# A change to a kernel

A Trainium2 kernel in Tile. Each change is traced through the code before it is run; then its result is given, and at the end why.

## The inputs

From the reference program:

~~~python
kernel_name = 'mk_conv_preact_d4_conv_nchw256_f1c7cb'
~~~

The reference program's inputs, by name, type and shape:

~~~text
x: float32 [4, 256, 56, 56]
L0_conv_reduce_w: float32 [64, 256]
L0_conv_reduce_b: float32 [64]
L0_conv_span_w: float32 [784, 64]
L0_conv_span_b: float32 [784]
L1_conv_w1: float32 [256, 256, 3, 3]
L1_conv_g1: float32 [256]
L1_conv_b1: float32 [256]
L1_conv_rm1: float32 [256]
L1_conv_rv1: float32 [256]
L1_conv_w2: float32 [256, 256, 3, 3]
L1_conv_g2: float32 [256]
L1_conv_b2: float32 [256]
L1_conv_rm2: float32 [256]
L1_conv_rv2: float32 [256]
L2_conv_w1: float32 [64, 256]
L2_conv_bn1_gamma: float32 [64]
L2_conv_bn1_beta: float32 [64]
L2_conv_bn1_mean: float32 [64]
L2_conv_bn1_var: float32 [64]
L2_conv_w2: float32 [784, 64]
L2_conv_b2: float32 [784]
L2_conv_bn2_gamma: float32 [256]
L2_conv_bn2_beta: float32 [256]
L2_conv_bn2_mean: float32 [256]
L2_conv_bn2_var: float32 [256]
L3_conv_W: float32 [256, 256]
L3_conv_b: float32 [256]
~~~

## The kernel

This version passes the check below. Parts that the changes do not touch are left out, as marked.

~~~python
from contextlib import ExitStack
import numpy as np
import concourse.bass as bass
import concourse.tile as tile
from concourse import mybir
from concourse._compat import with_exitstack
from concourse.masks import make_identity
F32 = mybir.dt.float32
AF = mybir.ActivationFunctionType
ALU = mybir.AluOpType
PSUM = bass.MemoryType.PSUM
DRAM = bass.MemoryType.DRAM
P = 128
B, C, H, W = 4, 256, 56, 56
NB = C // P
HW = H * W
PAD = 3
HP, WP = H + 2 * PAD, W + 2 * PAD
R = 64
G, GC = 16, 16
GB = P // GC
KK = 7
CR = 8
NCHUNK = H // CR
GN_EPS = 1e-5
BN_EPS = 1e-5
TY, TX = 3, 8
QY, QX = TY + KK - 1, TX + KK - 1
Q = QY * QX
NTY, NTX = -(-H // TY), W // TX
NT = NTY * NTX
TP = TY * TX
NSB = 7
HS = NSB * QY
ZF = (TY - 1) * QX + TX - 1
ZN = ZF + Q
PB = 3
ROWS_H = 9
NH = -(-H // ROWS_H)
O_PARTS = ((4, (0, 5), 5, 30), (2, (10,), 9, 26))
NXW = 3
WT, WPOS = W // 4, 6
CV_ROWS = 20
C1_ROWS = [(0, 20), (20, 38), (38, 56)]
C2_ROWS = [(0, 16), (16, 36), (36, 56)]
ST_ROWS = 4
(L1_G1, L1_B1, L1_M1, L1_V1, L1_G2, L1_B2, L1_M2, L1_V2, L2_G, L2_B, L2_M, L2_V, L3_B) = range(13)
(L0_RB, L2_G1, L2_B1, L2_M1, L2_V1) = range(5)
def run(g):
    for _ in g:
        pass
# ... lines 52 to 71 left out
):
    nc = tc.nc
    const = ctx.enter_context(tc.tile_pool(name="const", bufs=1))
    small = ctx.enter_context(tc.tile_pool(name="small", bufs=3))
    dram = ctx.enter_context(tc.tile_pool(name="dram", bufs=1, space=DRAM))
    arena = ctx.enter_context(tc.tile_pool(name="arena", bufs=1))
    def new_block():
        return arena.tile([P, HW], F32, name="xs", bufs=3)
    def new_h():
        return arena.tile([P, NT * TP], F32, name="hp")
    xv = x.rearrange("b (cb p) h w -> b cb p (h w)", p=P)
    ov = out.rearrange("b (cb p) h w -> b cb p (h w)", p=P)
    def stage(n):
        return [
            [dram.tile([P, HW], F32, name=f"x{n}_{b}_{cb}") for cb in range(NB)] for b in range(B)
        ]
    src = [[[xv[b, cb] for cb in range(NB)] for b in range(B)], stage(1), stage(2), stage(3)]
    z2_dram = dram.tile([P, G // 2, ZN], F32, name="z2_dram")
    zb2_dram = dram.tile([Q, G, TP], F32, name="zb2_dram")
    m_dram = [[dram.tile([NCHUNK, CR * W], F32, name=f"m{b}_{cb}") for cb in range(NB)] for b in range(B)]
    sf_dram = [dram.tile([NCHUNK, CR * W], F32, name=f"sf{b}") for b in range(B)]
    gavg_sb = const.tile([P, P], F32, name="gavg_sb")
    nc.scalar.dma_start(gavg_sb, gavg)
    ident_sb = const.tile([P, P], F32, name="ident_sb")
    make_identity(nc, ident_sb)
    cp = const.tile([P, NB, 13], F32, name="cp")
    nc.scalar.dma_start(cp, cpar.rearrange("(cb p) n -> p cb n", p=P))
    rp = const.tile([P, 5], F32, name="rp")
    for i in range(2):
        nc.scalar.dma_start(rp[i * R : (i + 1) * R, :], rpar)
    mhalf = const.tile([P, NB], F32, name="mhalf")
    nc.gpsimd.memset(mhalf, -0.5)
    def rsqrt_eps(dst, s, eps):
        nc.vector.tensor_scalar_add(dst, s, eps)
        nc.gpsimd.tensor_tensor(dst, dst, mhalf[:, : dst.shape[1]], ALU.pow)
    def by_channel(i):
        return cp[:, :, i]
    def by_row(i):
        return rp[:, i : i + 1]
    bn = {}
    def batch_norms():
        folds = (
            ("1", by_channel, L1_G1, L1_B1, L1_M1, L1_V1, NB),
            ("2", by_channel, L1_G2, L1_B2, L1_M2, L1_V2, NB),
            ("4", by_channel, L2_G, L2_B, L2_M, L2_V, NB),
            ("3", by_row, L2_G1, L2_B1, L2_M1, L2_V1, 1),
        )
        for name, par, _, _, _, var, n in folds:
            bn["s" + name] = const.tile([P, n], F32, name=f"bn{name}_s")
            bn["t" + name] = const.tile([P, n], F32, name=f"bn{name}_t")
            rsqrt_eps(bn["s" + name], par(var), BN_EPS)
        yield
        par_of = bn["par"] = {}
        for n in (2, 4):
            par_of[n] = const.tile([P, n], F32, name=f"par{n}_sb")
            nc.vector.tensor_reduce(
                par_of[n],
                ident_sb.rearrange("p (a e i) -> p e a i", e=n, i=GC),
                mybir.AxisListType.XY,
                ALU.add,
            )
            yield
        for i in range(3):
            for name, par, gamma, beta, mean, _, _ in folds:
                s, t = bn["s" + name], bn["t" + name]
                if i == 0:
                    nc.vector.tensor_mul(s, s, par(gamma))
                elif i == 1:
                    nc.vector.tensor_mul(t, par(mean), s)
                else:
                    nc.vector.tensor_sub(t, par(beta), t)
            yield
        s4 = bn["s4"]
        bn["s4"] = {}
        for n in (2, 4):
            bn["s4"][n] = const.tile([P, n, NB], F32, name=f"s4_{n}")
            for i in range(n):
                nc.vector.tensor_scalar_mul(bn["s4"][n][:, i, :], s4, par_of[n][:, i : i + 1])
            yield
    norm_sb = const.tile([P, 4, B, 2, NB], F32, name="norm_sb")
    norms = [[[norm_sb[:, i, b, k, :] for k in range(2)] for b in range(B)] for i in range(4)]
    def new_sums(n, pool, bufs=2):
        return pool.tile([P, n, 6], F32, name="st", bufs=bufs)
    def norm_steps(st, one_bank, layer, b, cb):
        rstd, shift = (t[:, cb : cb + 1] for t in norms[layer][b])
        mv = small.tile([P, 2], F32, name="mv")
        nc.vector.bn_aggr(mv, st)
        yield
        ps = one_bank()
        nc.tensor.matmul(ps[:, 0:1], gavg_sb, mv[:, 0:1], start=True, stop=True)
        yield
        gm = small.tile([P, 1], F32, name="gm")
        nc.vector.tensor_copy(gm, ps[:, 0:1])
        d = small.tile([P, 1], F32, name="d")
        nc.vector.tensor_sub(d, mv[:, 0:1], gm)
        nc.vector.tensor_mul(d, d, d)
        nc.vector.tensor_add(d, d, mv[:, 1:2])
        yield
        ps = one_bank()
        nc.tensor.matmul(ps[:, 0:1], gavg_sb, d, start=True, stop=True)
        yield
        rsqrt_eps(rstd, ps[:, 0:1], GN_EPS)
        yield
        nc.vector.scalar_tensor_tensor(shift, gm, -1.0, rstd, ALU.mult, ALU.mult)
        yield
    def mark():
        return len(nc.cur_bb.bb.instructions)
    def in_order(since):
        last = {}
        for i in nc.cur_bb.bb.instructions[since:]:
            if i.engine in last:
                tc.add_manual_dep(
                    i,
                    last[i.engine].name,
                    mybir.DependencyInfo(mybir.DependencyClass.NoSync, mybir.DependencyReason.DATA),
                    reason="program order",
                )
            last[i.engine] = i
    def field(t):
        return t[:, ZF : ZF + KK * QX].rearrange("p (y x) -> p y x", x=QX)[:, :, :KK]
    def load_block(dst, block, parts=(NCHUNK,)):
        j = 0
        for n in parts:
            at = slice(j * CR * W, (j + n) * CR * W)
            nc.sync.dma_start(dst[:, at], block[:, at])
            j += n
    def involution_layer(layer, xin, xout, red, span, sb, xs_of, ahead=None, pending=None):
        with ExitStack() as es:
            wpool = es.enter_context(tc.tile_pool(name="iw", bufs=1))
            big = es.enter_context(tc.tile_pool(name="ibig", bufs=1))
            work = es.enter_context(tc.tile_pool(name="iwork", bufs=2))
            banks = es.enter_context(tc.tile_pool(name="banks", bufs=4, space=PSUM))
            def two_banks():
                return banks.tile([P, 2, 512], F32, name="ps")
            def one_bank():
                return two_banks()[:, 0, :]
            def warm(n, by):
                ps = one_bank()
                for _ in range(n):
                    nc.tensor.matmul(ps[:, :P], ident_sb, by, start=True, stop=True)
            def load(b, cb, parts=(NCHUNK,)):
                xs_of[b, cb] = new_block()
                load_block(xs_of[b, cb], xin[b][cb], parts)
            since = mark()
            if layer == 0:
                load(0, 0, (4, 3))
                load(0, 1, (2, 2, 2, 1))
                nc.scalar.copy(norm_sb[:, 3, B - 1, 1, :], mhalf)
            red_sb = wpool.tile([P, NB, 2, R], F32, name="red_sb")
            def load_red():
                for i in range(2):
                    eng = nc.gpsimd if layer == 0 else nc.scalar
                    eng.dma_start(red_sb[:, :, i], red.rearrange("(cb p) r -> p cb r", p=P))
            if layer == 2:
                load_red()
            z_sb = wpool.tile([P, G // 2, ZN], F32, name="z_sb")
            zb_sb = wpool.tile([Q, G, TP], F32, name="zb_sb")
            def make_tables(z_sb, zb_sb, span, sb, scratch, eng, parts):
                n = NB * KK * KK * GB
                taps = scratch[:, :n].rearrange("p (cb k g) -> p cb k g", cb=NB, g=GB)
                for i in range(2):
                    for cb in range(NB):
                        eng.dma_start(taps[i * R : (i + 1) * R, cb], span[cb * R : (cb + 1) * R])
                bias_g = scratch[:, n : n + KK * KK].rearrange("p (y x) -> p y x", y=KK)
                bias_f = scratch[:, n + KK * KK : n + KK * KK + ZN]
                nc.gpsimd.memset(z_sb, 0.0)
                nc.gpsimd.memset(bias_f, 0.0)
                for i in range(2):
                    eng.dma_start(
                        bias_g[i * R : i * R + G].rearrange("g y x -> g (y x)"),
                        sb.rearrange("(g i) k -> g i k", i=GC)[:, 0, :],
                    )
                yield
                for i in range(2):
                    half = slice(i * R, (i + 1) * R)
                    for cb in range(NB):
                        m = GB // 2
                        for gp in range(m):
                            nc.scalar.copy(
                                field(z_sb[half, cb * m + gp, :]),
                                taps[half, cb, :, 2 * gp + i].rearrange("p (y x) -> p y x", x=KK),
                            )
                            yield
                for i in range(2):
                    half = slice(i * R, i * R + G)
                    nc.scalar.copy(field(bias_f[half]), bias_g[half])
                yield
                n = TP // parts
                zb = zb_sb.rearrange("q g (k i) -> q i k g", i=2)
                for p0 in range(0, TP, n):
                    pair = two_banks()
                    for p in range(p0, p0 + n):
                        k, i = divmod(p - p0, 2)
                        half = slice(i * R, i * R + G)
                        z0 = ZF - p // TX * QX - p % TX
                        nc.tensor.matmul(
                            pair[:Q, i, k * G : (k + 1) * G],
                            bias_f[half, z0 : z0 + Q],
                            ident_sb[half, half],
                            start=True,
                            stop=True,
                        )
                    nc.scalar.copy(
                        zb[:, :, p0 // 2 : (p0 + n) // 2],
                        pair[:Q, :, : n // 2 * G].rearrange("q i (k g) -> q i k g", g=G),
                    )
                    yield
            def sums(b, cb):
                st = new_sums(NCHUNK, work, 3)
                sums_of[b, cb] = st
                for j in range(NCHUNK):
                    nc.vector.bn_stats(st[:, j, :], xs_of[b, cb][:, j * CR * W : (j + 1) * CR * W])
                    yield
            sums_of = {}
# ... lines 286 to 288 left out
            strip_sb = wpool.tile([P, HS, QX], F32, name="strip_sb")
# ... lines 290 to 310 left out
            def window(ty):
                k, j = divmod(ty, TY)
                return (0, NSB, 2 * NSB - 1)[j] + k
            def next_windows():
# ... lines 315 to 317 left out
                xw = work.tile([Q, NTY, P], F32, name="xw", bufs=NXW)
# ... lines 319 to 331 left out
            def bottleneck(b):
                rstd, shift = norms[layer][b]
                redn = work.tile([P, NB, 2, R], F32, name="redn", bufs=1)
# ... lines 335 to 349 left out
                hb = small.tile([P, 1], F32, name="hb")
# ... lines 351 to 357 left out
                for j in range(0, NH, 2):
# ... lines 359 to 375 left out
                    for i, m in enumerate(halves):
                        rows = min(ROWS_H, H - (j + i) * ROWS_H)
                        a0, n = (j + i) * ROWS_H // TY, -(-rows // TY)
                        for py in range(min(rows, TY)):
                            dst = hp[m, py, :, a0 : a0 + n, :]
                            if layer == 0:
                                nc.scalar.activation(dst, s[m, py, :, :n, :], AF.Identity, bias=hb[m])
                            else:
                                nc.scalar.activation(
                                    dst, s[m, py, :, :n, :], AF.Relu, bias=hb[m], scale=bn["s3"][m]
                                )
                        if len(halves) > 1:
# ... lines 388 to 390 left out
            def begin():
                steps = lambda g, n: [next(g) for _ in range(n)]
                tables = make_tables(z_sb, zb_sb, span, sb, new_block(), nc.gpsimd, 1)
                next(tables)
                load_red()
                hp = new_h().rearrange("p (y x a t) -> p y x a t", y=TY, x=TX, t=NTX)
                nc.gpsimd.memset(strip_sb, 0.0)
                nc.gpsimd.memset(hp[:, TY - 1, :, NTY - 1, :], 0.0)
                h_of[0] = hp
                folds = batch_norms()
                sums0, sums1 = sums(0, 0), sums(0, 1)
                redn = work.tile([P, NB, 2, R], F32, name="redn", bufs=1)
                rstd, shift = norms[0][0]
                next(folds)
                steps(tables, 17)
                warm(8, xs_of[0, 0][:, :P])
                steps(sums0, NCHUNK)
                norm = norm_of(0, 0, 0, sums_of[0, 0])
                steps(norm, 2)
                next(folds)
                steps(norm, 1)
                warm(2, ident_sb)
                steps(norm, 1)
                steps(folds, 2)
                steps(norm, 1)
                steps(sums1, 2)
                steps(norm, 1)
                nc.vector.tensor_scalar_mul(redn[:, 0], red_sb[:, 0], rstd[:, 0:1])
                steps(sums1, NCHUNK - 2)
                next(tables)
                warm(8, ident_sb)
                pairs = [two_banks() for _ in range(4)]
                bank = pairs[3][:, 1, :]
                norm = norm_steps(sums_of[0, 1], lambda: bank, 0, 0, 1)
                def products(j, ci):
                    y0 = j * ROWS_H
                    rows = min(ROWS_H, H - y0)
                    nc.tensor.matmul(
                        pairs[j // 2][:, j % 2, : rows * W],
                        redn[:, ci].rearrange("p i r -> p (i r)"),
                        xs_of[0, ci][:, y0 * W : (y0 + rows) * W],
                        start=(ci == 0),
                        stop=(ci == NB - 1),
                    )
                for j in range(NH):
                    products(j, 0)
                steps(norm, 2)
                next(folds)
                steps(norm, 2)
                next(folds)
                steps(norm, 2)
                nc.vector.tensor_scalar_mul(redn[:, 1], red_sb[:, 1], rstd[:, 1:2])
                for ci in range(NB):
                    nc.tensor.matmul(
                        bank[:, 1:2],
                        red_sb[:, ci].rearrange("p i r -> p (i r)"),
# ... lines 447 to 450 left out
                hb = small.tile([P, 1], F32, name="hb")
                nc.vector.tensor_add(hb, bank[:, 1:2], by_row(L0_RB))
                for j in range(NH):
                    products(j, 1)
                    rows = min(ROWS_H, H - j * ROWS_H)
                    a0, n = j * ROWS_H // TY, -(-rows // TY)
                    s = pairs[j // 2][:, j % 2, : ROWS_H * W].rearrange("p (a y t x) -> p y x a t", y=TY, t=NTX, x=TX)
                    for py in range(min(rows, TY)):
                        dst = hp[:, py, :, a0 : a0 + n, :]
                        if (j + py) % 2 == 0:
                            nc.scalar.activation(dst, s[:, py, :, :n, :], AF.Identity, bias=hb)
                        else:
                            nc.vector.tensor_scalar_add(dst, s[:, py, :, :n, :], hb)
                return folds
            def tap_matrices(b, cb, hooks):
                hp = h_of[b]
                kt = big.tile([Q, GB, TP // PB, NT, PB], F32, name="kt")
                for n in range(GB // 2 * TP // PB):
                    gp, pb = divmod(n, TP // PB)
                    ps = two_banks()
                    for k in range(PB):
                        py, px = divmod(pb * PB + k, TX)
                        z0 = ZF - py * QX - px
                        for i in range(2):
                            nc.tensor.matmul(
                                ps[:Q, i, k * NT : (k + 1) * NT],
                                z_sb[i * R : (i + 1) * R, cb * GB // 2 + gp, z0 : z0 + Q],
                                hp[i * R : (i + 1) * R, py, px].rearrange("p a t -> p (a t)"),
                                start=True,
                                stop=True,
                            )
                    g0, p0 = 2 * gp, pb * PB
                    if n % 4 == 1:
                        for i in range(2):
                            for k in range(PB):
                                nc.scalar.activation(
                                    kt[:, g0 + i, pb, :, k],
                                    ps[:Q, i, k * NT : (k + 1) * NT],
                                    AF.Identity,
                                    bias=zb_sb[:, cb * GB + g0 + i, p0 + k : p0 + k + 1],
                                )
                    else:
                        nc.vector.tensor_tensor(
                            kt[:, g0 : g0 + 2, pb],
                            ps[:Q, :, : PB * NT].rearrange("q i (k t) -> q i t k", k=PB),
                            zb_sb[:, cb * GB + g0 : cb * GB + g0 + 2, p0 : p0 + PB]
                            .unsqueeze(2)
                            .to_broadcast([Q, 2, NT, PB]),
                            ALU.add,
                        )
                    for h in hooks.get(n, ()):
                        h()
                return kt
            def apply(b, cb, kt, tx, xw):
                img = xs_of[b, cb].rearrange("p (h w) -> p h w", w=W)
                y0 = 0
                for ng, tys, nty, rows in O_PARTS:
# ... lines 508 to 523 left out
                    un = work.tile([P, 2, O_PARTS[0][3] // 2 * TX], F32, name="un")
# ... lines 525 to 542 left out
            if layer == 2:
                sin_sb = wpool.tile([H, H], F32, name="sin_sb")
                nc.sync.dma_start(sin_sb, cs[:, H:])
                cs2_sb = wpool.tile([P, W], F32, name="cs2_sb")
                nc.sync.dma_start(cs2_sb, cs2)
                cmean = wpool.tile([P, 32], F32, name="cmean")
                nc.gpsimd.memset(cmean, 1.0 / C)
                one = wpool.tile([P, 1], F32, name="one")
                nc.gpsimd.memset(one, 1.0)
                m2_of = [wpool.tile([H, W], F32, name=f"m2_{cb}") for cb in range(NB)]
                half = wpool.tile([P, H], F32, name="half")
                nc.gpsimd.memset(half, 0.0)
                first_of, cf_of = {}, {}
            def gx_tile():
                return work.tile([P, CR * W], F32, name="gx", bufs=3)
            def dead(b, cb, at, n):
                if b < B - 1:
                    return xs_of[b, cb][:, at : at + n]
                if None not in xs_of:
                    xs_of[None] = new_block()
                return xs_of[None][:, at : at + n]
            def channel_mean(b, cb):
                xs = xs_of[b, cb]
                rstd, shift = norms[3][b]
                if cb == 0:
                    first_of[b] = small.tile([P, NB], F32, name="first")
# ... lines 569 to 577 left out
                for k, t in enumerate((rstd, shift)):
                    c = small.tile([P, 32], F32, name=f"mean{k}", bufs=1)
# ... lines 580 to 592 left out
                add = small.tile([P, 1], F32, name="add")
# ... lines 594 to 603 left out
            def gate_factors(b):
# ... lines 605 to 607 left out
                cf = small.tile([P, NB], F32, name="cf")
# ... lines 609 to 642 left out
                scale = small.tile([P, NB], F32, name="gscale")
                bias = small.tile([P, NB], F32, name="gbias")
# ... lines 645 to 649 left out
                sf = small.tile([H, W], F32, name="sf", bufs=1)
# ... lines 651 to 654 left out
            def gate_chunk(b, j, cb):
                rstd, shift = norms[3][b]
                at = slice(j * CR * W, (j + 1) * CR * W)
                if cb == 0:
                    sf_of[b] = work.tile([P, CR * W], F32, name="sfb", bufs=2)
# ... lines 660 to 664 left out
                xn = work.tile([P, CR * W], F32, name="gn", bufs=1)
# ... lines 666 to 675 left out
            def last_ones():
                by = ident_sb[:, : CR * CR]
                for i, axes in enumerate(("p (j r) -> p r j", "p (j r) -> p j r")):
                    last_xn[i] = dead(B - 1, NB - 1, 6 * CR * W + 128 + i * CR, CR)
                    nc.vector.tensor_reduce(last_xn[i], by.rearrange(axes, r=CR), mybir.AxisListType.X, ALU.add)
# ... lines 681 to 733 left out
            def last_gates(b):
                rstd, shift = norms[3][b]
                inv = small.tile([P, 1], F32, name="inv", bufs=1)
                nc.vector.reciprocal(inv, rstd[:, 1:2])
                cfx = small.tile([P, 1], F32, name="cfx", bufs=1)
                nc.vector.tensor_add(cfx, cf_of[b][:, 1:2], inv)
                back = small.tile([P, 1], F32, name="back", bufs=1)
                nc.vector.scalar_tensor_tensor(back, shift[:, 1:2], -1.0, inv, ALU.mult, ALU.mult)
                ps = one_bank()
                nc.tensor.matmul(ps[:H, :W], half, cs2_sb, start=True, stop=True)
                rows = dead(b, NB - 1, 0, CR * W)[:H]
                nc.vector.tensor_tensor(
                    rows.rearrange("y (r w) -> y r w", r=CR),
                    ps[:H, :W].unsqueeze(1).to_broadcast([H, CR, W]),
                    last_xn[0][:H].unsqueeze(2).to_broadcast([H, CR, W]),
                    ALU.mult,
                )
                for j in range(NCHUNK):
                    at = slice(j * CR * W, (j + 1) * CR * W)
                    sf = one_bank()[:, : CR * W]
                    nc.tensor.matmul(sf, last_xn[1][:H, j : j + 1].to_broadcast([H, P]), rows, start=True, stop=True)
                    for cb in range(NB):
                        xs, xn = xs_of[b, cb][:, at], last_xn[j, cb]
                        f = cfx if cb == 1 else cf_of[b][:, cb : cb + 1]
                        nc.vector.scalar_tensor_tensor(xn, sf, f, xn, ALU.add, ALU.mult)
                        if cb == 0:
                            nc.gpsimd.tensor_tensor(xs, xs, xn, ALU.add)
                            nc.gpsimd.dma_start(ov[b, cb][:, at], xs)
                        else:
                            nc.scalar.activation(xs, xn, AF.Identity, bias=back)
                            nc.sync.dma_start(ov[b, cb][:, at], xs)
            def step(g):
                return lambda: next(g, None)
            def place(hooks, g, at):
                for n in at:
                    hooks.setdefault(n, []).append(step(g))
            def norm_of(layer, b, cb, st):
                return norm_steps(st, one_bank, layer, b, cb)
            hooks0 = {}
            if layer == 0:
                place(hooks0, begin(), (2, 5))
            else:
                since = mark()
                nc.sync.dma_start(z_sb, z2_dram)
                nc.sync.dma_start(zb_sb, zb2_dram)
                run(bottleneck(0))
                hooks0[3] = list(pending[0])
            next_strip()
            for i in range(NXW):
                hooks0.setdefault(2 + 5 * i, []).extend((next_windows, next_strip))
            def last_column(sums):
                return lambda: sums(NTX - 1)
            def load_step(b, cb):
                return lambda: load(b, cb)
            chunks, begun = [], [0, 0]
            def advance(i):
                def go():
                    if begun[i] < len(chunks):
                        next(chunks[begun[i]], None)
                        begun[i] += 1
                return go
            next_load, next_gate = (advance(i) for i in range(2))
            def tables2():
                scratch = room["rows"] = new_block()
                n0 = NB * KK * KK * GB + KK * KK + ZN
                z2 = scratch[:, n0 : n0 + G // 2 * ZN].rearrange("p (g z) -> p g z", g=G // 2)
                n0 += G // 2 * ZN
                zb2 = scratch[:Q, n0 : n0 + G * TP].rearrange("p (g t) -> p g t", g=G)
                yield from make_tables(z2, zb2, span2, sb2, scratch, nc.sync, 6)
                nc.sync.dma_start(z2_dram, z2)
                nc.sync.dma_start(zb2_dram, zb2)
                yield
            prev = None
            for u, (b, cb) in enumerate(units):
                hooks = hooks0 if u == 0 else {}
                if prev is not None:
                    pb, pc, st, last_sums = prev
                    hooks.setdefault(1, []).append(last_column(last_sums))
                    place(hooks, norm_of(layer + 1, pb, pc, st), (2, 6, 7, 11, 12, 13))
                    if layer == 2 and u < 3:
                        g = norm_of(2, B - 1, u - 1, pending[1][u - 1])
# ... lines 815 to 826 left out
                if b + 1 < B:
                    n = 16 if layer == 0 else (26, 21)[cb]
                    hooks.setdefault(n, []).append(load_step(b + 1, cb))
                if layer == 0 and cb == 1 and b + 1 < B:
                    place(hooks, norm_of(0, b + 1, 0, sums_of[b + 1, 0]), (15, 19, 20, 24, 25, 26))
                last_image = layer == 0 and b == B - 1
                if last_image and cb == 0:
                    g2 = tables2()
                    place(hooks, g2, (16,))
                elif last_image:
                    place(hooks, g2, (3, 6, 10, 14, 18, 22, 23))
                    hooks.setdefault(28, []).append(ahead[0])
                kt = tap_matrices(b, cb, hooks)
                early = [[] for _ in range(NTX)]
                late = [[] for _ in range(NTX)]
# ... lines 842 to 850 left out
                            def norm_last():
                                yield from norm_of(0, b + 1, 1, sums_of[b + 1, 1])
# ... lines 853 to 879 left out
                st = small.tile([P, NTX, 6], F32, name="st_last", bufs=1) if last else new_sums(NTX, work, 3)
                img = xs_of[b, cb].rearrange("p (h w) -> p h w", w=W)
                def column_sums(tx, st=st, img=img):
                    nc.vector.bn_stats(st[:, tx, :], img[:, :, tx * TX : (tx + 1) * TX])
# ... lines 884 to 898 left out
            if layer == 2:
# ... lines 900 to 909 left out
                for _ in range(2):
                    next(normed)
                next(factors)
                run(normed)
                for _ in range(2):
                    next(factors)
                last_gates(b)
            in_order(since)
            return st
    room = {}
    def load_rows(i, xin):
        y0, y1 = C1_ROWS[i % 3]
        lo, hi = max(0, y0 - 1), min(H, y1 + 1)
        n = (CV_ROWS + 2) * W
        for ci in range(NB):
            dst = room["rows"][:, ci * n : ci * n + (hi - lo) * W]
            nc.sync.dma_start(dst, xin[i // 3][ci][:, lo * W : hi * W])
    def raw_weights(ci, part, parts, eng):
        n = 9 * C // parts
        t = room["h" if ci == 0 else "v2"]
        w = wc1[ci * P : (ci + 1) * P].rearrange("c k n -> c (k n)")
        eng.dma_start(t[:, part * n : (part + 1) * n], w[:, part * n : (part + 1) * n])
    def begin_conv():
        room["v2"] = new_block()
        load_rows(0, src[1])
        raw_weights(1, 0, 1, nc.sync)
    def begin_weights(part):
        if part == 0:
            room["h"] = new_h()
        raw_weights(0, part, 3, nc.scalar)
    def conv_layer(xin, xout, st, ahead):
        with ExitStack() as es:
            wpool = es.enter_context(tc.tile_pool(name="cw", bufs=1))
            work = es.enter_context(tc.tile_pool(name="cwork", bufs=2))
            mm_ps = es.enter_context(tc.tile_pool(name="cmm_ps", bufs=8, space=PSUM))
            def one_bank():
                return mm_ps.tile([P, 512], F32, name="mm")
            tt, stt = nc.vector.tensor_tensor, nc.vector.scalar_tensor_tensor
            KS, K2 = (1, 2, 3, 4, 0, 5), (1, 2, 3)
            u1_sb = wpool.tile([P, NB, 3, WPOS, C], F32, name="u1_sb")
            ux_sb = wpool.tile([P, NB, len(K2), C], F32, name="ux_sb")
            u2_sb = wpool.tile([P, NB, 3, WPOS, C], F32, name="u2_sb")
            room["xr"] = new_block()
            NY, NX = NB * CV_ROWS * WT, CV_ROWS * W
            n_xr = [0]
            def new_xr():
                n_xr[0] += 1
                at = (n_xr[0] - 1) % 2 * NX
                return room["xr"][:, at : at + NX]
            last_y = wpool.tile([P, NY], F32, name="last_y")
            def y_tile(k):
                if k < 5:
                    return room["h"][:, k * NY : (k + 1) * NY]
                return room["xr"][:, 2 * NX : 2 * NX + NY] if k == 5 else last_y
            n_v2, n_h = [0], [0]
            def new_v2():
                n_v2[0] += 1
                at = (n_v2[0] - 1) % 5 * NY
                return room["v2"][:, at : at + NY]
            def new_half():
                n_h[0] += 1
                return room["v2" if n_h[0] % 2 else "xr"][:, 5 * NY : 5 * NY + NY // 2]
            def row_weights(u, wc, raw=None):
                ws = []
                for ci in range(NB):
                    w = wc[ci * P : (ci + 1) * P].rearrange("c (y x) n -> c y x n", y=3)
                    nc.sync.dma_start(u[:, ci, :, 0, :], w[:, :, 0, :])
                    nc.sync.dma_start(u[:, ci, :, 5, :], w[:, :, 2, :])
                    us = [u[:, ci, :, k, :] for k in range(WPOS)]
                    if raw is None:
                        w1 = new_xr()[:, : 3 * C].rearrange("p (y n) -> p y n", y=3)
                        nc.scalar.dma_start(w1, w[:, :, 1, :])
                        ws.append((us[0], w1, us[5], *us[1:5]))
                    else:
                        r = raw[ci][:, : 9 * C].rearrange("p (y x n) -> p x y n", y=3, x=3)
                        ws.append((r[:, 0], r[:, 1], r[:, 2], *us[1:5]))
                yield
                for w0, w1, w2, u1, u2, u3, u4 in ws:
                    tt(u2, w0, w2, ALU.add)
                    tt(u1, u2, w1, ALU.add)
                    tt(u2, u2, w1, ALU.subtract)
                    yield
                for w0, w1, w2, u1, u2, u3, u4 in ws:
                    stt(u4, w2, 4.0, w0, ALU.mult, ALU.add)
                    stt(u3, w1, 2.0, u4, ALU.mult, ALU.add)
                    stt(u4, w1, -2.0, u4, ALU.mult, ALU.add)
                    yield
            def column_weights(ci, k0, k1):
                w0, w1, w2 = (u1_sb[:, ci, y, k0:k1, :] for y in range(3))
                x = ux_sb[:, ci, k0 - 1 : k1 - 1, :]
                s = new_v2()[:, : (k1 - k0) * C].rearrange("p (k n) -> p k n", n=C)
                tt(s, w0, w2, ALU.add)
                tt(x, s, w1, ALU.subtract)
                tt(w1, s, w1, ALU.add)
            ph1 = wpool.tile([P, 4, CV_ROWS + 2, NB, WT + 1], F32, name="ph1")
            nc.gpsimd.memset(ph1[:, 0, :, :, 0:1], 0.0)
            nc.gpsimd.memset(ph1[:, 1, :, :, WT : WT + 1], 0.0)
            ph2 = wpool.tile([P, 4, H + 2, NB, WT + 1], F32, name="ph2")
# ... lines 1008 to 1013 left out
            def scales(b):
                shift_of[b] = small.tile([P, NB], F32, name="shift2")
                nc.vector.tensor_add(shift_of[b], norms[1][b][1], bn["t2"])
            s1_6, s2_6 = (wpool.tile([P, NB], F32, name=f"s{k}_6") for k in (1, 2))
# ... lines 1018 to 1021 left out
            def rows1(i):
                y0, y1 = C1_ROWS[i % 3]
                return y0, y1, max(0, y0 - 1), min(H, y1 + 1)
            def load_residual(i, co):
                y0, y1 = C2_ROWS[i % 3]
                xr = new_xr()
                xr_of[i, co] = xr
                nc.sync.dma_start(xr[:, : (y1 - y0) * W], xin[i // 3][co][:, y0 * W : y1 * W])
            def phases(i):
                y0, y1, lo, hi = rows1(i)
                n, r0 = y1 - y0 + 2, lo - (y0 - 1)
                rstd, shift = norms[1][i // 3]
                if y0 == 0:
                    nc.vector.memset(ph1[:, :, 0], 0.0)
                if y1 == H:
                    nc.vector.memset(ph1[:, :, n - 1], 0.0)
                for ci in range(NB):
                    at = ci * (CV_ROWS + 2) * W
                    xr = room["rows"][:, at : at + (hi - lo) * W].rearrange("p (r t j) -> p j r t", t=WT, j=4)
                    for j in range(4):
                        q, t0 = (j + 1) % 4, (j + 1) // 4
                        dst = ph1[:, q, r0 : r0 + hi - lo, ci, t0 : t0 + WT]
                        s, t = rstd[:, ci : ci + 1], shift[:, ci : ci + 1]
                        nc.scalar.activation(dst, xr[:, j], AF.Identity, bias=t, scale=s)
                        yield
# ... lines 1047 to 1074 left out
            def new_v(key):
                v_of[key] = work.tile([P, WPOS, (CV_ROWS + 2) * NB, WT], F32, name="v")
                return v_of[key]
            def input1(i):
                y0, y1, _, _ = rows1(i)
                n = y1 - y0 + 2
                yield from transform(new_v((1, i)), ph1[:, :, :n], n)
            def input2(i):
                y0, y1 = C2_ROWS[i % 3]
                yield from transform(new_v((2, i)), ph2[:, :, y0 : y1 + 2], y1 - y0 + 2)
            def columns(i, k, half):
                y0, y1, _, _ = rows1(i)
                m = (y1 - y0) // 2
                v = v_of[1, i][:, k].rearrange("p (r e c) t -> p e r (c t)", e=2, c=NB)
                d = [v[:, 0, :m], v[:, 1, :m], v[:, 0, 1 : m + 1], v[:, 1, 1 : m + 1]]
                t = v2_of[i, k, half] = new_v2().rearrange("p (e r n) -> p e r n", e=2, n=NB * WT)
                pairs = ((1, 2, ALU.add), (2, 1, ALU.subtract)), ((0, 2, ALU.subtract), (1, 3, ALU.subtract))
                for e, (p, q, op) in enumerate(pairs[half]):
                    tt(t[:, e, :m], d[p], d[q], op)
            FIRST = [(K2[0], 0), (K2[0], 1), (K2[1], 0), (K2[1], 1), (K2[2], 0)]
            def run_all(items):
                while items:
                    items.pop(0)()
# ... lines 1098 to 1102 left out
                def y(name):
                    if name not in y_of:
                        t = {1: 0, 2: 1, 3: 2, "a": 3, "ya": 4, "yd": 5, "b": 6}[name]
                        y_of[name] = y_tile(t)[:, : NB * n * WT]
                    return y_of[name]
# ... lines 1108 to 1195 left out
            def conv2(i, after, sums, tail):
# ... lines 1197 to 1203 left out
                def part(k, co):
                    if k not in tiles:
                        tiles[k] = y_tile({"q": 1, "p": 0, "t": 3, "r": 2, "ya": 4, "yd": 5}[k])
                    return tiles[k][:, co * m : (co + 1) * m]
                for co in range(NB):
                    x = xr_of[i, co][:, : n * W]
                    res = work.tile([P, CV_ROWS * W], F32, name="res", bufs=1)[:, : n * W]
# ... lines 1211 to 1214 left out
                    def residual(y, j, rj=rj, co=co):
                        s2 = s2_6 if j in (1, 2) else bn["s2"]
                        y = y.rearrange("p (r t) -> p r t", t=WT)
                        stt(rj[:, j], y, s2[:, co : co + 1], rj[:, j], ALU.mult, ALU.add)
# ... lines 1219 to 1262 left out
                    def stats(ks, x=x, co=co):
                        for k in ks:
                            at = (k * ST_ROWS - y0) * W
                            nc.vector.bn_stats(sums[co][:, k, :], x[:, at : at + ST_ROWS * W])
# ... lines 1267 to 1273 left out
            def step(g):
                return lambda: next(g, None)
            def place(after, g, at):
                for k in at:
                    after[k].append(step(g))
# ... lines 1279 to 1283 left out
            since = mark()
            weights1, weights2 = row_weights(u1_sb, wc1, (room["h"], room["v2"])), row_weights(u2_sb, wc2)
            next(weights1)
            ps = one_bank()
            for _ in range(28):
                nc.tensor.matmul(ps[:, :P], ident_sb, ident_sb, start=True, stop=True)
            for _ in range(NB):
                next(weights1)
            run(phases(0))
            load_rows(1, xin)
            g = input1(0)
            for _ in range(4):
                next(g)
            run(weights1)
            run(g)
            scales(0)
            tail1, tail2, slow = [], [], [norm_steps(st, one_bank, 1, B - 1, NB - 1)]
            for s, (conv, i) in enumerate(order):
                after = [[] for _ in range(12)]
# ... lines 1303 to 1328 left out
                else:
                    if i % 3 == 0:
                        sums_of[i // 3] = [
                            new_sums(H // ST_ROWS, work, 4)
                            if i // 3 < B - 1
                            else small.tile([P, H // ST_ROWS, 6], F32, name=f"st_c{co}", bufs=1)
# ... lines 1335 to 1361 left out
    ahead = [begin_conv] + [lambda part=part: begin_weights(part) for part in range(3)]
    st = involution_layer(0, src[0], src[1], red0, span0, sb0, {}, ahead)
    blocks = {}
    def begin_last():
        for cb in range(NB):
            blocks[0, cb] = new_block()
            load_block(blocks[0, cb], src[2][0][cb])
    pending = conv_layer(src[1], src[2], st, begin_last)
    involution_layer(2, src[2], src[3], red2, span2, sb2, blocks, pending=pending)
def _layout(inputs):
    f = {k: np.asarray(v) for k, v in inputs.items()}
    def span(w):
        w = w.reshape(NB, GB, KK * KK, R).transpose(0, 3, 2, 1)
        return w.reshape(NB * R, KK * KK, GB)
    def span_bias(b):
        return np.repeat(b.reshape(G, KK * KK), GC, axis=0)
    def conv(w):
        return w.transpose(1, 2, 3, 0).reshape(C, 9, C)
# ... lines 1380 to 1408 left out
def kernel(**inputs):
# ... lines 1410 to 1413 left out
    for name, a in _layout(inputs).items():
        arrays[f"in_{name}_dram"] = a
        args.append(
            nc.dram_tensor(f"in_{name}_dram", a.shape, mybir.dt.from_np(a.dtype), kind="ExternalInput").ap()
        )
    args.append(nc.dram_tensor("out_0_dram", (B, C, H, W), F32, kind="ExternalOutput").ap())
# ... lines 1420 to 1424 left out
~~~

## The check

Each version is built for the chip and then run in the instruction-level simulator with its race detector on. The run must end, and the outputs must be finite and agree with the reference within bounds. A version can fail by a data race, a semaphore race, a deadlock, NaN or inf, wrong values, a read of memory that it has not written, or a refusal by the build. The simulator fills memory that was never written with NaN and refuses most reads of bytes that still belong to an earlier tile. Tile gives a tile its slot at its first write; tiles of one tag take their slots in the order in which the code first writes them, while other ready work may be reordered; a deadlock over slots is found when the kernel is built.

## Change 1, to the kernel above

~~~diff
--- before.py
+++ after.py
@@ -187,6 +187,27 @@
                     reason="program order",
                 )
             last[i.engine] = i
+    def bias_table(bias, sb, load, copy):
+        bias_g, bias_f = bias[:G, : KK * KK], bias[:G, KK * KK : KK * KK + ZN]
+        load(bias_g, sb.rearrange("(g i) k -> g i k", i=GC)[:, 0, :])
+        nc.gpsimd.memset(bias_f, 0.0)
+        yield
+        copy(field(bias_f), bias_g.rearrange("p (y x) -> p y x", y=KK))
+        yield
+    def window_biases(zb_sb, bias, ps):
+        bias_f = bias[:G, KK * KK : KK * KK + ZN]
+        for p in range(TP):
+            z0 = ZF - p // TX * QX - p % TX
+            nc.tensor.matmul(
+                ps[:Q, p * G : (p + 1) * G],
+                bias_f[:, z0 : z0 + Q],
+                ident_sb[:G, :G],
+                start=True,
+                stop=True,
+            )
+        nc.scalar.copy(
+            zb_sb.rearrange("q g p -> q p g"), ps[:Q, : TP * G].rearrange("q (p g) -> q p g", g=G)
+        )
     def field(t):
         return t[:, ZF : ZF + KK * QX].rearrange("p (y x) -> p y x", x=QX)[:, :, :KK]
     def load_block(dst, block, parts=(NCHUNK,)):
@@ -195,6 +216,7 @@
             at = slice(j * CR * W, (j + n) * CR * W)
             nc.sync.dma_start(dst[:, at], block[:, at])
             j += n
+    room = {}
     def involution_layer(layer, xin, xout, red, span, sb, xs_of, ahead=None, pending=None):
         with ExitStack() as es:
             wpool = es.enter_context(tc.tile_pool(name="iw", bufs=1))
@@ -214,7 +236,7 @@
                 load_block(xs_of[b, cb], xin[b][cb], parts)
             since = mark()
             if layer == 0:
-                load(0, 0, (4, 3))
+                load(0, 0, (2, 2, 2, 1))
                 load(0, 1, (2, 2, 2, 1))
                 nc.scalar.copy(norm_sb[:, 3, B - 1, 1, :], mhalf)
             red_sb = wpool.tile([P, NB, 2, R], F32, name="red_sb")
@@ -226,56 +248,23 @@
                 load_red()
             z_sb = wpool.tile([P, G // 2, ZN], F32, name="z_sb")
             zb_sb = wpool.tile([Q, G, TP], F32, name="zb_sb")
-            def make_tables(z_sb, zb_sb, span, sb, scratch, eng, parts):
-                n = NB * KK * KK * GB
-                taps = scratch[:, :n].rearrange("p (cb k g) -> p cb k g", cb=NB, g=GB)
+            def span_table(z_sb, span, scratch, load, copy):
+                taps = scratch[:, : NB * KK * KK * GB].rearrange("p (cb k g) -> p cb k g", cb=NB, g=GB)
                 for i in range(2):
                     for cb in range(NB):
-                        eng.dma_start(taps[i * R : (i + 1) * R, cb], span[cb * R : (cb + 1) * R])
-                bias_g = scratch[:, n : n + KK * KK].rearrange("p (y x) -> p y x", y=KK)
-                bias_f = scratch[:, n + KK * KK : n + KK * KK + ZN]
+                        load(taps[i * R : (i + 1) * R, cb], span[cb * R : (cb + 1) * R])
                 nc.gpsimd.memset(z_sb, 0.0)
-                nc.gpsimd.memset(bias_f, 0.0)
-                for i in range(2):
-                    eng.dma_start(
-                        bias_g[i * R : i * R + G].rearrange("g y x -> g (y x)"),
-                        sb.rearrange("(g i) k -> g i k", i=GC)[:, 0, :],
-                    )
                 yield
                 for i in range(2):
                     half = slice(i * R, (i + 1) * R)
                     for cb in range(NB):
                         m = GB // 2
                         for gp in range(m):
-                            nc.scalar.copy(
+                            copy(
                                 field(z_sb[half, cb * m + gp, :]),
                                 taps[half, cb, :, 2 * gp + i].rearrange("p (y x) -> p y x", x=KK),
                             )
                             yield
-                for i in range(2):
-                    half = slice(i * R, i * R + G)
-                    nc.scalar.copy(field(bias_f[half]), bias_g[half])
-                yield
-                n = TP // parts
-                zb = zb_sb.rearrange("q g (k i) -> q i k g", i=2)
-                for p0 in range(0, TP, n):
-                    pair = two_banks()
-                    for p in range(p0, p0 + n):
-                        k, i = divmod(p - p0, 2)
-                        half = slice(i * R, i * R + G)
-                        z0 = ZF - p // TX * QX - p % TX
-                        nc.tensor.matmul(
-                            pair[:Q, i, k * G : (k + 1) * G],
-                            bias_f[half, z0 : z0 + Q],
-                            ident_sb[half, half],
-                            start=True,
-                            stop=True,
-                        )
-                    nc.scalar.copy(
-                        zb[:, :, p0 // 2 : (p0 + n) // 2],
-                        pair[:Q, :, : n // 2 * G].rearrange("q i (k g) -> q i k g", g=G),
-                    )
-                    yield
             def sums(b, cb):
                 st = new_sums(NCHUNK, work, 3)
                 sums_of[b, cb] = st
@@ -390,35 +379,37 @@
                     yield
             def begin():
                 steps = lambda g, n: [next(g) for _ in range(n)]
-                tables = make_tables(z_sb, zb_sb, span, sb, new_block(), nc.gpsimd, 1)
+                scratch = new_block()
+                n = NB * KK * KK * GB
+                biases = bias_table(scratch[:, n:], sb, nc.gpsimd.dma_start, nc.scalar.copy)
+                tables = span_table(z_sb, span, scratch, nc.gpsimd.dma_start, nc.scalar.copy)
+                next(biases)
                 next(tables)
                 load_red()
                 hp = new_h().rearrange("p (y x a t) -> p y x a t", y=TY, x=TX, t=NTX)
                 nc.gpsimd.memset(strip_sb, 0.0)
                 nc.gpsimd.memset(hp[:, TY - 1, :, NTY - 1, :], 0.0)
                 h_of[0] = hp
+                next(biases)
+                run(tables)
+                window_biases(zb_sb, scratch[:, n:], one_bank())
                 folds = batch_norms()
                 sums0, sums1 = sums(0, 0), sums(0, 1)
                 redn = work.tile([P, NB, 2, R], F32, name="redn", bufs=1)
                 rstd, shift = norms[0][0]
-                next(folds)
-                steps(tables, 17)
-                warm(8, xs_of[0, 0][:, :P])
                 steps(sums0, NCHUNK)
                 norm = norm_of(0, 0, 0, sums_of[0, 0])
                 steps(norm, 2)
-                next(folds)
-                steps(norm, 1)
-                warm(2, ident_sb)
-                steps(norm, 1)
-                steps(folds, 2)
+                warm(4, ident_sb)
+                steps(norm, 2)
+                warm(8, ident_sb)
                 steps(norm, 1)
                 steps(sums1, 2)
                 steps(norm, 1)
                 nc.vector.tensor_scalar_mul(redn[:, 0], red_sb[:, 0], rstd[:, 0:1])
-                steps(sums1, NCHUNK - 2)
-                next(tables)
-                warm(8, ident_sb)
+                steps(sums1, 2)
+                next(folds)
+                steps(sums1, NCHUNK - 4)
                 pairs = [two_banks() for _ in range(4)]
                 bank = pairs[3][:, 1, :]
                 norm = norm_steps(sums_of[0, 1], lambda: bank, 0, 0, 1)
@@ -432,12 +423,15 @@
                         start=(ci == 0),
                         stop=(ci == NB - 1),
                     )
-                for j in range(NH):
+                for j in range(4):
                     products(j, 0)
                 steps(norm, 2)
                 next(folds)
+                products(4, 0)
                 steps(norm, 2)
                 next(folds)
+                products(5, 0)
+                products(6, 0)
                 steps(norm, 2)
                 nc.vector.tensor_scalar_mul(redn[:, 1], red_sb[:, 1], rstd[:, 1:2])
                 for ci in range(NB):
@@ -452,15 +446,13 @@
                 nc.vector.tensor_add(hb, bank[:, 1:2], by_row(L0_RB))
                 for j in range(NH):
                     products(j, 1)
+                for j in range(NH):
                     rows = min(ROWS_H, H - j * ROWS_H)
                     a0, n = j * ROWS_H // TY, -(-rows // TY)
                     s = pairs[j // 2][:, j % 2, : ROWS_H * W].rearrange("p (a y t x) -> p y x a t", y=TY, t=NTX, x=TX)
                     for py in range(min(rows, TY)):
                         dst = hp[:, py, :, a0 : a0 + n, :]
-                        if (j + py) % 2 == 0:
-                            nc.scalar.activation(dst, s[:, py, :, :n, :], AF.Identity, bias=hb)
-                        else:
-                            nc.vector.tensor_scalar_add(dst, s[:, py, :, :n, :], hb)
+                        nc.scalar.activation(dst, s[:, py, :, :n, :], AF.Identity, bias=hb)
                 return folds
             def tap_matrices(b, cb, hooks):
                 hp = h_of[b]
@@ -771,7 +763,7 @@
                 return norm_steps(st, one_bank, layer, b, cb)
             hooks0 = {}
             if layer == 0:
-                place(hooks0, begin(), (2, 5))
+                place(hooks0, begin(), (1, 2, 4, 6, 7))
             else:
                 since = mark()
                 nc.sync.dma_start(z_sb, z2_dram)
@@ -795,13 +787,14 @@
             next_load, next_gate = (advance(i) for i in range(2))
             def tables2():
                 scratch = room["rows"] = new_block()
-                n0 = NB * KK * KK * GB + KK * KK + ZN
-                z2 = scratch[:, n0 : n0 + G // 2 * ZN].rearrange("p (g z) -> p g z", g=G // 2)
-                n0 += G // 2 * ZN
-                zb2 = scratch[:Q, n0 : n0 + G * TP].rearrange("p (g t) -> p g t", g=G)
-                yield from make_tables(z2, zb2, span2, sb2, scratch, nc.sync, 6)
+                n = NB * KK * KK * GB
+                z2 = scratch[:, n : n + G // 2 * ZN].rearrange("p (g z) -> p g z", g=G // 2)
+                room["bias"] = scratch[:, NB * (CV_ROWS + 2) * W :]
+                biases = bias_table(room["bias"], sb2, nc.sync.dma_start, nc.gpsimd.tensor_copy)
+                next(biases)
+                yield from span_table(z2, span2, scratch, nc.sync.dma_start, nc.gpsimd.tensor_copy)
+                next(biases)
                 nc.sync.dma_start(z2_dram, z2)
-                nc.sync.dma_start(zb2_dram, zb2)
                 yield
             prev = None
             for u, (b, cb) in enumerate(units):
@@ -834,8 +827,8 @@
                     g2 = tables2()
                     place(hooks, g2, (16,))
                 elif last_image:
-                    place(hooks, g2, (3, 6, 10, 14, 18, 22, 23))
-                    hooks.setdefault(28, []).append(ahead[0])
+                    place(hooks, g2, (1,))
+                    hooks.setdefault(16, []).append(ahead[0])
                 kt = tap_matrices(b, cb, hooks)
                 early = [[] for _ in range(NTX)]
                 late = [[] for _ in range(NTX)]
@@ -916,7 +909,6 @@
                 last_gates(b)
             in_order(since)
             return st
-    room = {}
     def load_rows(i, xin):
         y0, y1 = C1_ROWS[i % 3]
         lo, hi = max(0, y0 - 1), min(H, y1 + 1)
@@ -1284,12 +1276,12 @@
             since = mark()
             weights1, weights2 = row_weights(u1_sb, wc1, (room["h"], room["v2"])), row_weights(u2_sb, wc2)
             next(weights1)
-            ps = one_bank()
-            for _ in range(28):
-                nc.tensor.matmul(ps[:, :P], ident_sb, ident_sb, start=True, stop=True)
             for _ in range(NB):
                 next(weights1)
             run(phases(0))
+            zb2 = room["bias"][:Q, KK * KK + ZN : KK * KK + ZN + G * TP].rearrange("p (g t) -> p g t", g=G)
+            window_biases(zb2, room["bias"], one_bank())
+            nc.sync.dma_start(zb2_dram, zb2)
             load_rows(1, xin)
             g = input1(0)
             for _ in range(4):
~~~

### Trace

1. Hunks in order.
- New `bias_table`: loads `bias_g` on partitions `:G`, clears `bias_f`, copies into `field(bias_f)`. New `window_biases`: 24 matmuls into one PSUM bank, one copy into `zb_sb`.
- `room = {}` moves up.
- `load(0, 0, ...)` is split as (2, 2, 2, 1).
- `make_tables` becomes `span_table`: `taps` loads, `z_sb` memset, 16 copies, with no bias part.
- `begin`: tables and biases run first; `warm` counts change; `folds` gets 3 steps instead of 6.
- `products(j, 0)` is interleaved with `norm`; evacuation into `hp` runs on ScalarE only.
- `folds` hooks become (1, 2, 4, 6, 7).
- `tables2`: new offsets in the tag `xs` tile `room["rows"]`, new `room["bias"]`, GpSimd copies, `zb2_dram` store removed.
- Hooks for `g2`: `(3, 6, 10, 14, 18, 22, 23)` becomes `(1,)`; `ahead[0]` moves from 28 to 16.
- `conv_layer`: 28 warm matmuls removed; `window_biases` into `zb2` and the `zb2_dram` store added.

2. Constants. Q = 9·14 = 126, ZF = 2·14 + 7 = 35, ZN = 161, TP = 24, G = 16, n = 2·49·8 = 784, HW = 3136.

3. `window_biases` shapes. Output columns run to 24·16 = 384, within the bank's 512. For p = 0, z0 = 35 and the slice is 35:161. For p = 11, z0 = 35 − 14 − 3 = 18. For p = 23, z0 = 0 and the slice is 0:126. All lie inside `bias_f`, which the memset covers whole. Both operands start at partition 0 with 16 rows, so one row tile writes the bank. Each matmul has `start=True`, which clears bits and leaves data (the Trainium skill, "PSUM — Partial Sum Buffer"), so earlier columns survive. The copy maps column p·G + g to `zb_sb[q, g, p]`, the layout `tap_matrices` reads.

4. `begin` ordering. `next(biases)` writes `bias_g` (columns 784:833) and `bias_f` (833:994). The second `next(biases)` copies the field, then `window_biases` reads it. `run(tables)` exhausts all 16 copies into `z_sb`. Layer 0's tables are complete.

5. `folds` count. `batch_norms` yields 1 + 2 + 3 + 2 = 8 times. Old: 6 in `begin` plus 2 hooks. New: 3 in `begin` plus 5 hooks, also 8. The later steps write `bn` values; layer 0's printed code uses `AF.Identity` with `hb` and reads none of them before the hooks run.

6. PSUM groups in `begin`. NH = 7; `products(j, ci)` uses `pairs[j // 2][:, j % 2]`, so j = 6 is `pairs[3]` bank 0 and `bank` is bank 1 of that tile. The calls with ci = 0 cover j = 0..3, 4, 5, 6, each before its ci = 1 call. The `norm` matmuls with `start=True` touch `bank` only, so no open group loses its bits. `window_biases` and the `warm` calls take their `ps` tiles before `pairs` is allocated, and no new `ps` tile is needed while the four pairs are live. `sums1` gets 2 + 2 + 3 = 7 steps before `norm_steps(sums_of[0, 1], ...)` reads it.

7. `tables2` step count. Is one hook in the cb = 1 unit enough? `place` appends `step(g)`, which is `next(g, None)`, one resume per listed index. The yields of `tables2` are those of `span_table` (1 + 16) plus the final one, 18 in all; `nc.sync.dma_start(z2_dram, z2)` is emitted on resume 18. The printed hooks give resume 1 at index 16 of unit cb = 0 and resume 2 at index 1 of unit cb = 1.

8. Check against the passing version. There the yields were 1 + 16 + 1 + 6 + 1 = 25, against 1 + 7 = 8 printed hooks. Since `z2_dram` is read in layer 2 and that version passes, at least 17 further resumes are not printed (lines 815–826, 842–850, 853–879 and 884–898 are left out). The number 17 equals the 16 copies plus the bias copy, and the 7 printed hooks equal the 6 matmul parts plus the store. In the new version 1 + 17 = 18 already reaches the store, and the hook at index 1 is at most one spare resume, which `next(g, None)` absorbs. The count therefore does not show a missing store. Where those resumes sit is unseen; the arithmetic fits their lying between the two printed placements.

9. Scratch layout in `room["rows"]`. `taps` is 0:784; `z2` is 784:784 + 8·161 = 2072. `room["bias"]` starts at 2·22·56 = 2464: `bias_g` 2464:2513, `bias_f` 2513:2674, `zb2` 2674:2674 + 384 = 3058, below 3136. `load_rows` writes at most ci·1232 + 22·56, ending at 2464, so the bias area survives both `load_rows(0)` and `load_rows(1)`.

10. `ahead[0]` at index 16. `load_rows(0, src[1])` overwrites columns 0:1176 and 1232:2408, which overlap `taps` and `z2`. It must be traced after the `z2_dram` store. By step 8 the store is emitted by resume 18, at the latest at index 1 of that unit, before index 16; Tile then orders the load after the store's read. `src[1][0]` was stored in image 0's units. `begin_conv` also takes `room["v2"] = new_block()` from the three `xs` slots. Live then are `xs_of[3, 1]`, `room["rows"]` and `xs_of[3, 0]`, whose readers lie in the previous unit and the hooks up to index 13 as printed. Any later reader is in left-out lines; the same slot was taken at index 28 before, and no printed release falls between 16 and 28.

11. GpSimd copies. `nc.gpsimd.tensor_copy` on SBUF operands only is legal. Source and destination share partitions: `half` starts at 0 or 64, `bias` at 0. The Trainium skill, "GPSIMD Engine Reference", warns that consecutive Pool instructions are not a barrier across cores. Here the memset of `z2` and the copies into it meet on the same partitions, which one core serves, and Tile tracks the write-after-write on the tile. The neighbouring `pow` calls touch other tiles.

12. `next(biases)` after the `yield from` runs on resume 18 and fills `field(bias_f)`. In `conv_layer`, `window_biases(zb2, room["bias"], one_bank())` reads `bias_f`, writes all of `zb2` on 126 partitions, and `dma_start(zb2_dram, zb2)` follows it. Layer 2's `dma_start(zb_sb, zb2_dram)` is traced later. The bank comes from tag `mm` with 8 slots, replacing the removed warm tile, which nothing read.

13. Weighing. No printed line gives a fault: counts, offsets and PSUM groups close. The riskiest new access is `load_rows(0, src[1])` over `z2` at index 16, closed by `nc.sync.dma_start(z2_dram, z2)` on resume 18, which rests on the unprinted resumes inferred in step 8. If those came so late or were so few that the store fell after `ahead[0]` or not at all, layer 2 would read an overwritten or unwritten table. The forecast is a pass.

Verdict before the run: it passes the check (chance of passing: 72 in 100).

### Result

The version passed the check. It also gave the right result on a Trainium2 chip.

## Why change 1 passed

A near version failed with a data race:

~~~text
PsumBankConflict: PSUM bank conflict (core 0): PE WRITE(ps_178) and the earlier PE WRITE(ps_178) both use PSUM bank 0, partitions 0-31, and nothing orders them: the earlier instruction is PE instruction #1 and engine PE is only synchronized with PE instructions through #0. PSUM collision: two Tensor Engine matmuls from different row tiles (stationary operands at SBUF partitions 0 and 64, tiling mode 32x128) write the same PSUM bank quadrant (partitions 0-125 and 0-125) without ordering. The PE array runs different row tiles of one tiling mode concurrently; on trn2 this is NRT error 1004 (PSUM_COLLISION) at 4 or more fp32 columns per matmul and silently wrong sums at 1-2 columns.
[cut]
~~~

From that version to this one:

~~~diff
--- before.py
+++ after.py
@@ -189,26 +189,18 @@
             last[i.engine] = i
     def bias_table(bias, sb, load, copy):
-        bias_g = bias[:, : KK * KK].rearrange("p (y x) -> p y x", y=KK)
-        bias_f = bias[:, KK * KK : KK * KK + ZN]
-        for i in range(2):
-            load(
-                bias_g[i * R : i * R + G].rearrange("g y x -> g (y x)"),
-                sb.rearrange("(g i) k -> g i k", i=GC)[:, 0, :],
-            )
+        bias_g, bias_f = bias[:G, : KK * KK], bias[:G, KK * KK : KK * KK + ZN]
+        load(bias_g, sb.rearrange("(g i) k -> g i k", i=GC)[:, 0, :])
         nc.gpsimd.memset(bias_f, 0.0)
         yield
-        for i in range(2):
-            half = slice(i * R, i * R + G)
-            copy(field(bias_f[half]), bias_g[half])
+        copy(field(bias_f), bias_g.rearrange("p (y x) -> p y x", y=KK))
         yield
     def window_biases(zb_sb, bias, ps):
-        bias_f = bias[:, KK * KK : KK * KK + ZN]
+        bias_f = bias[:G, KK * KK : KK * KK + ZN]
         for p in range(TP):
-            half = slice(p % 2 * R, p % 2 * R + G)
             z0 = ZF - p // TX * QX - p % TX
             nc.tensor.matmul(
                 ps[:Q, p * G : (p + 1) * G],
-                bias_f[half, z0 : z0 + Q],
-                ident_sb[half, half],
+                bias_f[:, z0 : z0 + Q],
+                ident_sb[:G, :G],
                 start=True,
                 stop=True,
~~~

The most exposed place is `window_biases`, which packs 24 matmul outputs (24·16 = 384 columns) into a single PSUM bank. The original `make_tables` alternated operands between partitions 0 and 64 and was protected by `pair[:Q, i, k * G : (k + 1) * G]`, one bank per row tile. The new code has one bank, with no wait or explicit drain between its matmuls, so it must use one row tile. `bias_f[:, z0 : z0 + Q]`, with `bias_f` taken from `bias[:G, ...]`, and `ident_sb[:G, :G]` keep every matmul at partition 0.

The near version kept `half = slice(p % 2 * R, p % 2 * R + G)` while writing `ps[:Q, p * G : (p + 1) * G]`. Its message reports stationary operands at SBUF partitions 0 and 64 writing partitions 0-125 of bank 0, PE instructions #1 and a later one. These are likely two early values of p, one even and one odd; the message does not name them.

The rule comes from the message and from the Trainium skill, "PSUM — Partial Sum Buffer": different row tiles of one tiling mode run concurrently and must not write one bank and quadrant unordered. At 16 columns per matmul a chip would likely report error 1004 (not run). This version also gave the right result on a chip.

The trace in hindsight. Step 11 is false in one claim, named below; Step 3 decided it: "Both operands start at partition 0 with 16 rows, so one row tile writes the bank", the property the near version lacked. Step 13 ranked `load_rows(0, src[1])` over `z2` as riskier than that bank.

Steps 7, 8 and 10 rested on left-out lines: the unprinted resumes of `g2` were inferred (at least 25 − 8 = 17), and later readers of the `xs` slot were unseen. The pass settles the outcome, that `z2` is stored to `z2_dram` before it is overwritten and that `ahead[0]` at 16 finds a slot, but not where those resumes sit. Step 11's one-core argument is false: the Q7 cores are counted from the operand's start partition, so the memset of `z2` (from partition 0) writes partitions 64-127 with cores 4-7, while the copies with `half` at 64 write them with cores 0-3. The ordering of these writes rests on Tile's tracking.

To carry over. When a change merges matmul outputs from two PSUM banks into one, check the start partition of each matmul's operands: matmuls from different row tiles of one tiling mode that write one quadrant with no wait or explicit drain between them need separate banks, or all must be moved to one row tile.
